# Layernorm, ReLU, graph attention with masked softmax, ELU and residual add

A Trainium2 kernel in raw Bass, and a series of changes to it. Each change is traced through the code, then its result is given.

A prologue normalizes `x`, transposes it through the PE with a ReLU, and forms `hs`, the scores `sc` and the row `s1_bc`, group by group over 8 groups of 4 tiles. The DVE then reduces the score extremes and the column norms of W into `flag`, and `chosen` makes each engine wait on `flag_ready` and load that value. With `general == 0`, four super tiles use factored exponentials split into fp16 halves, with a four-slot `ring`, two `mask` and two `w` buffers, and eight PSUM banks as accumulators. With `general == 1`, 32 row tiles run a plain softmax with its row maximum, keeping scratch in slices of `late` and storing `g_res` from the Pool queue. All ordering between engines and DMAs is by explicit semaphores.

## The reference

~~~python
import numpy as np
import jax
import jax.numpy as jnp
def _softmax(x, axis=-1):
    return jax.nn.softmax(x, axis=axis)
def _gelu(x):
    return jax.nn.gelu(x, approximate=True)
def _silu(x):
    return jax.nn.silu(x)
def _sigmoid(x):
    return jax.nn.sigmoid(x)
def _layernorm(x, axis=-1, eps=1e-05):
    m = jnp.mean(x, axis=axis, keepdims=True)
    v = jnp.var(x, axis=axis, keepdims=True)
    return (x - m) / jnp.sqrt(v + eps)
def _scatter_add(tgt, idx, src, axis=0):
    return tgt.at[idx].add(src)
def _segment_sum(src, seg, n):
    return jax.ops.segment_sum(src, seg, n)
kernel_name = 'mk_adj_preln_d1_adj_r2_e39c36'
def setup_inputs(seed: int=0):
    np.random.seed(seed)
    _w = jnp.asarray
    def _rec_inputs():
        import jax
        import jax.numpy as jnp
        _gk = jax.random.key(seed)
        x = -0.0005207 + 1.001 * jax.random.normal(jax.random.fold_in(_gk, 1), (4096, 128), jnp.float32)
        _w = (1.0 + jnp.arange(4096, dtype=jnp.float32)) ** (-0.5)
        _w = _w / _w.mean()
        _pij = jnp.clip(0.00390625 * _w[:, None] * _w[None, :], 0.0, 1.0)
        _a = jax.random.uniform(jax.random.fold_in(_gk, 2), (4096, 4096)) < _pij
        adj = _a.astype(jnp.int32)
        return (x, adj)
    x, adj = _rec_inputs()
    def _L0_gnn_setup():
        import jax, jax.numpy as jnp
        import numpy as np
        ALPHA = 0.2
        NEG_INF = -9000000000000000.0
        key = jax.random.key(seed)
        k1, k2, k3, k4 = jax.random.split(key, 4)
        N, F_in, F_out = (4096, 128, 128)
        x = jax.random.normal(k1, (N, F_in), dtype=jnp.float32)
        adj = jax.random.randint(k2, (N, N), 0, 2, dtype=jnp.int32)
        W = jax.random.normal(k3, (F_in, F_out), dtype=jnp.float32) * (1.0 / np.sqrt(F_in))
        a = jax.random.normal(k4, (2 * F_out, 1), dtype=jnp.float32) * 0.05
        return {'x': x, 'adj': adj, 'W': W, 'a': a}
    _L0_gnn_all = _L0_gnn_setup()
    _L0_gnn_in = {k: v for k, v in _L0_gnn_all.items() if k in ('W', 'a')}
    del _L0_gnn_all
    return {'x': x, 'adj': adj, 'L0_gnn_W': _L0_gnn_in['W'], 'L0_gnn_a': _L0_gnn_in['a']}
def reference(x, adj, L0_gnn_W, L0_gnn_a):
    import jax
    import jax.numpy as jnp
    def _L0_gnn_ref(x, adj, W, a):
        import jax, jax.numpy as jnp
        import numpy as np
        ALPHA = 0.2
        NEG_INF = -9000000000000000.0
        h = x @ W
        F_out = h.shape[1]
        a1 = a[:F_out, 0]
        a2 = a[F_out:, 0]
        s1 = h @ a1
        s2 = h @ a2
        e = jax.nn.leaky_relu(s1[:, None] + s2[None, :], negative_slope=ALPHA)
        scores = jnp.where(adj > 0, e, NEG_INF)
        attention = jax.nn.softmax(scores, axis=1)
        h_prime = attention @ h
        return jax.nn.elu(h_prime)
    h = jnp.maximum(_layernorm(x, axis=-1), 0.0)
    x = x + _L0_gnn_ref(h, adj, L0_gnn_W, L0_gnn_a)
    return x
_drawn_inputs = setup_inputs
def setup_inputs(seed=0):
    import zlib
    import numpy as np
    out = dict(_drawn_inputs(seed))
    spreads = {}
    factors = {}
    for name, (base, spread) in spreads.items():
        noise = np.random.default_rng([zlib.crc32(name.encode()), seed]).standard_normal(out[name].shape)
        drawn = base * np.exp(spread * noise) if base else spread * noise
        out[name] = jnp.asarray(drawn.astype(out[name].dtype))
    for name, factor in factors.items():
        out[name] = (out[name] * factor).astype(out[name].dtype)
    return out
~~~

## The kernel

This version passes the check below.

~~~python
import concourse.bass as bass
from concourse import mybir
from contextlib import ExitStack
def gat_kernel(nc: bass.Bass, x: bass.AP, adj: bass.AP, adjT: bass.AP, W: bass.AP, wT: bass.AP, a: bass.AP,
               out: bass.AP):
    import math
    fp32 = mybir.dt.float32
    fp16 = mybir.dt.float16
    bf16 = mybir.dt.bfloat16
    i32 = mybir.dt.int32
    ALU = mybir.AluOpType
    ACT = mybir.ActivationFunctionType
    AX = mybir.AxisListType
    P = 128
    N, F = x.shape
    T = N // P
    GT = 4
    G = T // GT
    GC = GT * P
    ST = 8
    S = T // ST
    SC = ST * P
    U = T // GT
    UC = GT * SC
    R = 4
    D = F + 1
    EPS = 1e-5
    SLOPE = 0.2
    NEG = -9000000000000000.0
    LIFT = 2.0 ** 96
    LOGTOP = 12 * math.log(2.0)
    GSCALE = 1024.0
    WINDOW = -100.0
    NORM2_MAX, NORM2_MIN = 30.0, 2.0 ** -8
    TRUNC = 1.0 - 2.0 ** -11
    x_v = x.rearrange("(p t) f -> p t f", p=P)
    out_v = out.rearrange("(p t) f -> p t f", p=P)
    adj_v = adj.rearrange("(p t) n -> t p n", p=P)
    ctx = ExitStack()
    with ctx:
        def sb(name, shape, dt=fp32):
            return ctx.enter_context(nc.sbuf_tensor(name, shape, dt))
        def sem(name):
            return ctx.enter_context(nc.semaphore(name))
        xs = sb("xs", [P, T, F])
        ww = sb("ww", [P, F + 2])
        wT_sb = sb("wT_sb", [P, F])
        a_sb = sb("a_sb", [P, 2])
        wa_bc = sb("wa_bc", [P, P])
        ident = sb("ident", [P, P])
        ones = sb("ones", [P, P])
        bst = sb("bst", [P, T, 6])
        mv = sb("mv", [P, T, 2])
        std = sb("std", [P, T])
        rstd = sb("rstd", [P, T])
        ysum = sb("ysum", [P, G + 1])
        ysum_bc = sb("ysum_bc", [P, P])
        hsum = sb("hsum", [P, F])
        hs = sb("hs", [P, T, D])
        sc = sb("sc", [P, T, 2])
        st = sb("st", [P, 4])
        m5 = sb("m5", [P, 1])
        diag = sb("diag", [4, 4])
        mx = sb("mx", [P, 4])
        bias_cq = sb("bias_cq", [P, 1])
        neg_m2 = sb("neg_m2", [P, 1])
        viol = sb("viol", [P, 4])
        flag = sb("flag", [P, 1], i32)
        sq = sb("sq", [P, F])
        cp = sb("cp", [P, N])
        qf = sb("qf", [P, T])
        qp = sb("qp", [P, T])
        vf = sb("vf", [P, T])
        gf = sb("gf", [P, 2, GT, D])
        gs = sb("gs", [P, T, 2 * D], fp16)
        ring = sb("ring", [P, R, UC], i32)
        mask = sb("mask", [P, 2, UC], bf16)
        w = sb("w", [P, 2, GT, SC])
        xn = w[:, 0, 0, :].rearrange("p (g k f) -> p g k f", g=2, k=GT)
        yT = w[:, 0, 1, :].rearrange("p (g n) -> p g n", g=2)
        zt = sb("zt", [P, ST])
        rt = sb("rt", [P, ST])
        late = sb("late", [P, ST * (2 * D + 2 * F)])
        s1_bc = late[:, 0:N]
        acc = late[:, 0:ST * 2 * D].rearrange("p (k c) -> p k c", k=ST)
        res = late[:, ST * 2 * D:ST * (2 * D + F)].rearrange("p (k c) -> p k c", k=ST)
        en = late[:, ST * (2 * D + F):ST * (2 * D + 2 * F)].rearrange("p (k c) -> p k c", k=ST)
        row_adj = ring[:, 0, :]
        scores = w[:, 0, :, :].rearrange("p b n -> p (b n)")
        penalty = w[:, 1, :, :].rearrange("p b n -> p (b n)")
        scores_t = scores.rearrange("p (q t) -> p t q", t=T)
        s2_bc = cp[:, :]
        s2_bc_t = cp[:, :].rearrange("p (q t) -> p t q", t=T)
        probs_T = late[:, 0:GC]
        g_hp = late[:, GC:GC + F]
        g_en = late[:, GC + F:GC + 2 * F]
        g_res = late[:, GC + 2 * F:GC + 3 * F]
        g_cols = late[:, GC + 3 * F:GC + 3 * F + 4]
        neg_max, den = g_cols[:, 0:1], g_cols[:, 1:2]
        ps = ctx.enter_context(nc.psum_tensor("ps", [P, 8, 512], fp32))
        cp16 = cp[:, :].bitcast(fp16).rearrange("p (n h) -> p n h", h=2)
        qp16 = qp[:, :].bitcast(fp16).rearrange("p (n h) -> p n h", h=2)
        w16 = [[w[:, k, b, :].bitcast(fp16).rearrange("p (n h) -> p n h", h=2) for b in range(GT)] for k in range(2)]
        x_in = [sem(f"x_in{c}") for c in range(4)]
        w_in = sem("w_in")
        adj_in = [sem(f"adj_in{k}") for k in range(R)]
        out_done = sem("out_done")
        ident_zero = sem("ident_zero")
        ident_ready = sem("ident_ready")
        wa_mm = sem("wa_mm")
        ww_ready = sem("ww_ready")
        norm_ready = sem("norm_ready")
        dve_step = sem("dve_step")
        act_step = sem("act_step")
        pool_step = sem("pool_step")
        var_ready = sem("var_ready")
        std_ready = sem("std_ready")
        xn_ready = sem("xn_ready")
        xT_ready = sem("xT_ready")
        yT_ready = sem("yT_ready")
        h_mm = sem("h_mm")
        s1_mm = sem("s1_mm")
        h_ready = sem("h_ready")
        s1_ready = sem("s1_ready")
        ysum_ready = sem("ysum_ready")
        hsum_mm = sem("hsum_mm")
        hsum_ready = sem("hsum_ready")
        st_ready = sem("st_ready")
        st_t = sem("st_t")
        diag_ready = sem("diag_ready")
        mx_mm = sem("mx_mm")
        bias_ready = sem("bias_ready")
        flag_ready = sem("flag_ready")
        v_ready = sem("v_ready")
        qc_hi = sem("qc_hi")
        qc_ready = sem("qc_ready")
        gf_ready = sem("gf_ready")
        g_hi = sem("g_hi")
        g_ready = sem("g_ready")
        mask_ready = sem("mask_ready")
        w_ready = sem("w_ready")
        w_used = sem("w_used")
        acc_done = sem("acc_done")
        evac_a = sem("evac_a")
        evac_d = sem("evac_d")
        t_ready = sem("t_ready")
        r_ready = sem("r_ready")
        hp_ready = sem("hp_ready")
        hz_ready = sem("hz_ready")
        en_ready = sem("en_ready")
        res_ready = sem("res_ready")
        gen_col = sem("gen_col")
        gen_row = sem("gen_row")
        gen_s2 = sem("gen_s2")
        gen_adj = sem("gen_adj")
        gen_step = sem("gen_step")
        gen_scores = sem("gen_scores")
        gen_probs = sem("gen_probs")
        gen_turned = sem("gen_turned")
        gen_copied = sem("gen_copied")
        gen_num = sem("gen_num")
        gen_min = sem("gen_min")
        gen_exp = sem("gen_exp")
        gen_res = sem("gen_res")
        gen_out = sem("gen_out")
        block = ctx.enter_context(nc.Block())
        def chosen(eng):
            eng.wait_ge(flag_ready, 1)
            return eng.value_load(flag[0:1, 0:1], min_val=0, max_val=1)
        @block.sync
        def _(sp):
            for c in range(4):
                sp.dma_start(xs[:, c * 8:(c + 1) * 8, :], x_v[:, c * 8:(c + 1) * 8, :]).then_inc(x_in[c], 16)
            for k in range(R):
                sp.dma_start(ring[:, k, :], adjT[k // U, k % U]).then_inc(adj_in[k], 16)
            adj_units = adjT.rearrange("s u p n -> (s u) p n")
            general = chosen(sp)
            with sp.If(general == 0):
                with sp.Fori(1, S * U // R) as r:
                    for k in range(R):
                        sp.wait_ge(mask_ready, r * R + (k - R + 1))
                        sp.dma_start(ring[:, k, :], adj_units[r * R + k]).then_inc(adj_in[k], 16)
            with sp.If(general == 1):
                for k in range(R):
                    sp.wait_ge(adj_in[k], 16)
                sp.dma_start(row_adj, adj_v[0]).then_inc(gen_adj, 16)
                with sp.Fori(1, T) as t:
                    sp.wait_ge(gen_scores, t)
                    sp.dma_start(row_adj, adj_v[t]).then_inc(gen_adj, 16)
        @block.gpsimd
        def _(pool):
            nc.gpsimd.memset(ones[:, :], 1.0)
            nc.gpsimd.memset(hs[:, :, F:D], 1.0)
            nc.gpsimd.memset(ident[:, :], 0.0).then_inc(ident_zero, 1)
            pool.wait_ge(ident_zero, 1)
            nc.gpsimd.affine_select(out=ident[:, :], in_=ident[:, :], compare_op=ALU.not_equal, fill=1.0,
                                    base=0, pattern=[[-1, P]], channel_multiplier=1).then_inc(ident_ready, 1)
            general = chosen(pool)
            with pool.If(general == 0):
                pool.wait_ge(v_ready, 1)
                for u in range(U):
                    if u >= 2:
                        pool.wait_ge(g_ready, u - 1)
                    for k in range(GT):
                        t = u * GT + k
                        last = nc.gpsimd.tensor_scalar(gf[:, u % 2, k, :], hs[:, t, :], vf[:, t:t + 1], GSCALE,
                                                       ALU.mult, ALU.mult)
                    last.then_inc(gf_ready, 1)
                    pool.wait_ge(g_hi, u + 1)
                    nc.gpsimd.tensor_tensor(gs[:, u * GT:(u + 1) * GT, D:2 * D], gf[:, u % 2, :, :],
                                            gs[:, u * GT:(u + 1) * GT, 0:D], ALU.subtract).then_inc(g_ready, 1)
                with pool.Fori(0, S) as s:
                    pool.wait_ge(res_ready, s + 1)
                    pool.dma_start(out_v[:, bass.ds(s * ST, ST), :], res[:, :, :]).then_inc(out_done, 16)
                pool.wait_ge(out_done, 16 * S)
            with pool.If(general == 1):
                with pool.Fori(0, T) as t:
                    pool.wait_ge(gen_res, t + 1)
                    pool.dma_start(out_v[:, bass.ds(t, 1), :], g_res.unsqueeze(1)).then_inc(gen_out, 16)
                pool.wait_ge(gen_out, 16 * T)
        @block.tensor
        def _(pe):
            pe.wait_ge(w_in, 48)
            nc.tensor.matmul(ps[:, 7, 0:2], wT_sb[:, :], a_sb[:, :], start=True, stop=True).then_inc(wa_mm, 1)
            pe.wait_ge(ident_ready, 1)
            def transposes(g):
                pe.wait_ge(xn_ready, g + 1)
                if g >= 2:
                    pe.wait_ge(yT_ready, g - 1)
                for k in range(GT):
                    last = nc.tensor.transpose(ps[:, g % 2, k * P:(k + 1) * P], xn[:, g % 2, k, :], ident[:, :])
                last.then_inc(xT_ready, 1)
            transposes(0)
            pe.wait_ge(ww_ready, 1)
            for g in range(G):
                if g + 1 < G:
                    transposes(g + 1)
                pe.wait_ge(yT_ready, g + 1)
                if g >= 2:
                    pe.wait_ge(s1_ready, g - 1)
                nc.tensor.matmul(ps[:, 6 + g % 2, :], wa_bc[:, :], yT[:, g % 2, :], start=True,
                                 stop=True).then_inc(s1_mm, 1)
                if g >= 2:
                    pe.wait_ge(h_ready, g - 1)
                for k in range(GT):
                    last = nc.tensor.matmul(ps[:, 2 + 2 * (g % 2) + k // 2, (k % 2) * 256:(k % 2) * 256 + F + 2],
                                            yT[:, g % 2, k * P:(k + 1) * P], ww[:, :], start=True, stop=True)
                last.then_inc(h_mm, 1)
            pe.wait_ge(st_ready, 1)
            pe.wait_ge(norm_ready, 1)
            nc.tensor.transpose(ps[0:4, 0, 0:P], st[:, :], ident[:, :]).then_inc(st_t, 1)
            pe.wait_ge(diag_ready, 1)
            nc.tensor.matmul(ps[:, 1, 0:4], ones[0:4, :], diag[:, :], start=True, stop=True).then_inc(mx_mm, 1)
            pe.wait_ge(ysum_ready, 1)
            pe.wait_ge(s1_ready, G)
            nc.tensor.matmul(ps[:, 7, 0:F], ysum_bc[:, :], ww[:, 0:F], start=True, stop=True).then_inc(hsum_mm, 1)
            pe.wait_ge(hsum_ready, 1)
            pe.wait_ge(h_ready, G)
            pe.wait_ge(bias_ready, 1)
            def super_tile(s, first):
                for u in range(U):
                    if first:
                        pe.wait_ge(g_ready, u + 1)
                    for b in range(GT):
                        pe.wait_ge(w_ready, (s * U + u) * GT + b + 1)
                        jb = u * GT + b
                        for i in range(ST):
                            if jb == 0 and not first:
                                if i % 2 == 0:
                                    pe.wait_ge(evac_a, (s - 1) * 4 + i // 2 + 1)
                                else:
                                    pe.wait_ge(evac_d, (s - 1) * 4 + i // 2 + 1)
                            hi = w16[u % 2][b][:, i * P:(i + 1) * P, 1]
                            lo = w16[u % 2][b][:, i * P:(i + 1) * P, 0]
                            nc.tensor.matmul(ps[:, i, 0:2 * D], hi, gs[:, jb, :], start=(jb == 0), stop=False)
                            last = nc.tensor.matmul(ps[:, i, 0:D], lo, gs[:, jb, 0:D], start=False,
                                                    stop=(jb == T - 1))
                            if jb == T - 1:
                                last.then_inc(acc_done, 1)
                    if u < U - 1:
                        last.then_inc(w_used, 1)
            general = chosen(pe)
            with pe.If(general == 0):
                super_tile(0, True)
                with pe.Fori(1, S) as s:
                    super_tile(s, False)
            with pe.If(general == 1):
                with pe.Fori(0, T) as t:
                    pe.wait_ge(gen_col, t + 1)
                    nc.tensor.matmul(ps[:, 0, 0:P], sq[:, :], ident[:, :], start=True, stop=True).then_inc(gen_row, 1)
                with pe.Fori(0, T) as t:
                    pe.wait_ge(gen_probs, t + 1)
                    for g in range(G):
                        for k in range(GT):
                            last = nc.tensor.transpose(ps[:, 0, k * P:(k + 1) * P], scores_t[:, g * GT + k, :],
                                                       ident[:, :])
                        last.then_inc(gen_turned, 1)
                        pe.wait_ge(gen_copied, t * G + (g + 1))
                        for k in range(GT):
                            j = g * GT + k
                            last = nc.tensor.matmul(ps[:, 1, 0:F], probs_T[:, k * P:(k + 1) * P], hs[:, j, 0:F],
                                                    start=(j == 0), stop=(j == T - 1))
                    last.then_inc(gen_num, 1)
        @block.scalar
        def _(act):
            act.dma_start(wT_sb[:, :], wT).then_inc(w_in, 16)
            act.dma_start(ww[:, 0:F], W).then_inc(w_in, 16)
            act.dma_start(a_sb[:, :], a).then_inc(w_in, 16)
            act.wait_ge(w_in, 48)
            nc.scalar.activation(sq[:, :], wT_sb[:, :], ACT.Square, accum_out=st[:, 3:4]).then_inc(norm_ready, 1)
            def deviations(c):
                act.wait_ge(var_ready, c + 1)
                nc.scalar.activation(std[:, c * 8:(c + 1) * 8], mv[:, c * 8:(c + 1) * 8, 1], ACT.Sqrt,
                                     bias=EPS).then_inc(std_ready, 1)
            deviations(0)
            for c in range(4):
                if c < 3:
                    deviations(c + 1)
                for g in (2 * c, 2 * c + 1):
                    act.wait_ge(xT_ready, g + 1)
                    if g >= 2:
                        act.wait_ge(h_mm, g - 1)
                    nc.scalar.activation(yT[:, g % 2, :], ps[:, g % 2, :], ACT.Relu,
                                         accum_out=ysum[:, g:g + 1]).then_inc(yT_ready, 1)
                    act.wait_ge(s1_mm, g + 1)
                    nc.scalar.copy(s1_bc[:, g * GC:(g + 1) * GC], ps[:, 6 + g % 2, :]).then_inc(s1_ready, 1)
            act.wait_ge(bias_ready, 1)
            act.wait_ge(s1_ready, G)
            nc.scalar.activation(vf[:, :], sc[:, :, 1], ACT.Exp, bias=neg_m2[:, :]).then_inc(v_ready, 1)
            nc.scalar.activation(qf[:, :], sc[:, :, 1], ACT.Exp, bias=bias_cq[:, :],
                                 scale=SLOPE - 1.0).then_inc(act_step, 1)
            act.wait_ge(act_step, 1)
            nc.scalar.mul(qp16[:, :, 1], qf[:, :], TRUNC).then_inc(qc_hi, 1)
            for s in range(S):
                nc.scalar.activation(s1_bc[:, s * SC:(s + 1) * SC], s1_bc[:, s * SC:(s + 1) * SC], ACT.Exp,
                                     bias=bias_cq[:, :], scale=1.0 - SLOPE).then_inc(act_step, 1)
                act.wait_ge(act_step, s + 2)
                nc.scalar.mul(cp16[:, s * SC:(s + 1) * SC, 1], s1_bc[:, s * SC:(s + 1) * SC],
                              TRUNC).then_inc(qc_hi, 1)
            def g_high(u):
                act.wait_ge(gf_ready, u + 1)
                nc.scalar.copy(gs[:, u * GT:(u + 1) * GT, 0:D], gf[:, u % 2, :, :]).then_inc(g_hi, 1)
            def finish(s):
                for i in range(0, ST, 2):
                    act.wait_ge(acc_done, s * ST + i + 1)
                    nc.scalar.copy(acc[:, i, :], ps[:, i, 0:2 * D]).then_inc(evac_a, 1)
                act.wait_ge(r_ready, s + 1)
                for i in range(ST):
                    last = nc.scalar.mul(en[:, i, :], acc[:, i, 0:F], rt[:, i:i + 1])
                last.then_inc(hp_ready, 1)
                act.wait_ge(hz_ready, s + 1)
                nc.scalar.activation(en[:, :, :], en[:, :, :], ACT.Exp).then_inc(en_ready, 1)
            def units(s, first):
                for u in range(U):
                    if first:
                        g_high(u)
                    act.wait_ge(adj_in[u % R], 16 * (s * (U // R) + u // R + 1))
                    if not (first and u < 2):
                        act.wait_ge(w_ready, (s * U + u - 1) * GT)
                    nc.scalar.activation(mask[:, u % 2, :], ring[:, u % R, :], ACT.Relu,
                                         scale=LIFT).then_inc(mask_ready, 1)
                    if u == 1 and not first:
                        finish(s - 1)
            general = chosen(act)
            with act.If(general == 0):
                units(0, True)
                with act.Fori(1, S) as s:
                    units(s, False)
                finish(S - 1)
            with act.If(general == 1):
                with act.Fori(0, T) as t:
                    act.wait_ge(gen_scores, t + 1)
                    nc.scalar.activation(scores, scores, ACT.Exp, bias=neg_max, accum_out=den).then_inc(gen_probs, 1)
                    for g in range(G):
                        act.wait_ge(gen_turned, t * G + (g + 1))
                        nc.scalar.copy(probs_T, ps[:, 0, :]).then_inc(gen_copied, 1)
                    act.wait_ge(gen_min, t + 1)
                    nc.scalar.activation(g_en, g_en, ACT.Exp).then_inc(gen_exp, 1)
        @block.vector
        def _(dve):
            steps = [0]
            def step(ins):
                steps[0] += 1
                ins.then_inc(dve_step, 1)
                dve.wait_ge(dve_step, steps[0])
            dve.wait_ge(wa_mm, 1)
            step(nc.vector.tensor_copy(ww[:, F:F + 2], ps[:, 7, 0:2]))
            nc.vector.tensor_copy(wa_bc[:, :], ww[:, F:F + 1].to_broadcast([P, P])).then_inc(ww_ready, 1)
            def stats(c):
                dve.wait_ge(x_in[c], 16)
                for t in range(c * 8, c * 8 + 8):
                    last = nc.vector.bn_stats(bst[:, t, :], xs[:, t, :])
                step(last)
                for t in range(c * 8, c * 8 + 8):
                    last = nc.vector.bn_aggr(mv[:, t, :], bst[:, t, :])
                last.then_inc(var_ready, 1)
            def evac_h(g):
                dve.wait_ge(h_mm, g + 1)
                v = ps[:, 2 + 2 * (g % 2):4 + 2 * (g % 2), :].rearrange("p b (k c) -> p (b k) c", k=2)
                nc.vector.tensor_copy(hs[:, g * GT:(g + 1) * GT, 0:F], v[:, :, 0:F])
                nc.vector.tensor_copy(sc[:, g * GT:(g + 1) * GT, :], v[:, :, F:F + 2]).then_inc(h_ready, 1)
            stats(0)
            for c in range(4):
                if c < 3:
                    stats(c + 1)
                dve.wait_ge(std_ready, c + 1)
                step(nc.vector.reciprocal(rstd[:, c * 8:(c + 1) * 8], std[:, c * 8:(c + 1) * 8]))
                for g in (2 * c, 2 * c + 1):
                    if g >= 2:
                        dve.wait_ge(xT_ready, g - 1)
                    for k in range(GT):
                        t = g * GT + k
                        last = nc.vector.tensor_scalar(xn[:, g % 2, k, :], xs[:, t, :], mv[:, t, 0:1],
                                                       rstd[:, t:t + 1], ALU.subtract, ALU.mult)
                    last.then_inc(xn_ready, 1)
                    if g >= 1:
                        evac_h(g - 1)
            evac_h(G - 1)
            dve.wait_ge(h_ready, G)
            nc.vector.reduce_max(st[:, 0:2], sc[:, :, :].rearrange("p t c -> p c t"), AX.X)
            step(nc.vector.tensor_reduce(m5[:, :], sc[:, :, 1], AX.X, ALU.min))
            nc.vector.tensor_scalar(st[:, 2:3], m5[:, :], -1.0, None, ALU.mult).then_inc(st_ready, 1)
            dve.wait_ge(st_t, 1)
            step(nc.vector.reduce_max(m5[0:4, :], ps[0:4, 0, 0:P], AX.X))
            nc.vector.tensor_scalar(diag[:, :], ident[0:4, 0:4], m5[0:4, :], None, ALU.mult).then_inc(diag_ready, 1)
            dve.wait_ge(mx_mm, 1)
            step(nc.vector.tensor_copy(mx[:, :], ps[:, 1, 0:4]))
            step(nc.vector.tensor_tensor(viol[:, 0:1], mx[:, 0:1], mx[:, 2:3], ALU.max))
            nc.vector.tensor_scalar(bias_cq[:, :], viol[:, 0:1], SLOPE - 1.0, LOGTOP, ALU.mult, ALU.add)
            nc.vector.tensor_scalar(neg_m2[:, :], mx[:, 1:2], -1.0, None, ALU.mult).then_inc(bias_ready, 1)
            step(nc.vector.tensor_tensor(viol[:, 1:2], viol[:, 0:1], mx[:, 1:2], ALU.add))
            nc.vector.tensor_scalar(viol[:, 1:2], viol[:, 1:2], 1.0 - SLOPE, -WINDOW, ALU.mult, ALU.add)
            nc.vector.tensor_scalar(viol[:, 2:3], mx[:, 3:4], -NORM2_MAX, None, ALU.add)
            step(nc.vector.tensor_scalar(viol[:, 3:4], mx[:, 3:4], -1.0, NORM2_MIN, ALU.mult, ALU.add))
            step(nc.vector.reduce_max(m5[:, :], viol[:, 1:4], AX.X))
            nc.vector.tensor_scalar(flag[:, :], m5[:, :], 0.0, None, ALU.is_gt).then_inc(flag_ready, 1)
            dve.wait_ge(yT_ready, G)
            step(nc.vector.reduce_sum(ysum[:, G:G + 1], ysum[:, 0:G], AX.X))
            nc.vector.tensor_copy(ysum_bc[:, :], ysum[:, G:G + 1].to_broadcast([P, P])).then_inc(ysum_ready, 1)
            dve.wait_ge(qc_hi, 1)
            nc.vector.tensor_tensor(qp16[:, :, 0], qf[:, :], qp16[:, :, 1], ALU.subtract)
            dve.wait_ge(hsum_mm, 1)
            nc.vector.tensor_scalar(hsum[:, :], ps[:, 7, 0:F], 1.0 / N, None, ALU.mult).then_inc(hsum_ready, 1)
            for s in range(S):
                dve.wait_ge(qc_hi, s + 2)
                nc.vector.tensor_tensor(cp16[:, s * SC:(s + 1) * SC, 0], s1_bc[:, s * SC:(s + 1) * SC],
                                        cp16[:, s * SC:(s + 1) * SC, 1], ALU.subtract).then_inc(qc_ready, 1)
            dve.wait_ge(qc_ready, S)
            def evacuate(s):
                for i in range(1, ST, 2):
                    dve.wait_ge(acc_done, s * ST + i + 1)
                    nc.vector.tensor_copy(acc[:, i, :], ps[:, i, 0:2 * D]).then_inc(evac_d, 1)
            def finish(s):
                dve.wait_ge(evac_a, (s + 1) * 4)
                dve.wait_ge(evac_d, (s + 1) * 4)
                nc.vector.tensor_tensor(acc[:, :, 0:D], acc[:, :, 0:D], acc[:, :, D:2 * D],
                                        ALU.add).then_inc(t_ready, 1)
                dve.wait_ge(t_ready, 5 * s + 1)
                nc.vector.tensor_scalar(zt[:, :], acc[:, :, F], 0.0, None, ALU.is_equal).then_inc(t_ready, 1)
                dve.wait_ge(t_ready, 5 * s + 2)
                nc.vector.tensor_tensor(rt[:, :], acc[:, :, F], zt[:, :], ALU.add).then_inc(t_ready, 1)
                dve.wait_ge(t_ready, 5 * s + 3)
                nc.vector.reciprocal(rt[:, :], rt[:, :]).then_inc(r_ready, 1)
                dve.wait_ge(hp_ready, s + 1)
                for i in range(ST):
                    last = nc.vector.scalar_tensor_tensor(acc[:, i, 0:F], hsum[:, :], zt[:, i:i + 1], en[:, i, :],
                                                          ALU.mult, ALU.add)
                last.then_inc(t_ready, 1)
                dve.wait_ge(t_ready, 5 * s + 4)
                nc.vector.tensor_scalar(en[:, :, :], acc[:, :, 0:F], 0.0, None, ALU.min).then_inc(hz_ready, 1)
                dve.wait_ge(en_ready, s + 1)
                nc.vector.scalar_tensor_tensor(acc[:, :, 0:F], acc[:, :, 0:F], 0.0, en[:, :, :], ALU.max,
                                               ALU.add).then_inc(t_ready, 1)
                dve.wait_ge(t_ready, 5 * s + 5)
                nc.vector.scalar_tensor_tensor(res[:, :, :], acc[:, :, 0:F], -1.0, xs[:, bass.ds(s * ST, ST), :],
                                               ALU.add, ALU.add).then_inc(res_ready, 1)
            def units(s, first):
                for u in range(U):
                    dve.wait_ge(mask_ready, s * U + u + 1)
                    if u >= 2:
                        dve.wait_ge(w_used, s * (U - 1) + (u - 1))
                    elif not first and u == 0:
                        dve.wait_ge(w_used, s * (U - 1))
                    elif not first:
                        dve.wait_ge(acc_done, s * ST)
                    for b in range(GT):
                        t = u * GT + b
                        nc.vector.scalar_tensor_tensor(
                            w[:, u % 2, b, :], cp[:, bass.ds(s * SC, SC)], qp[:, t:t + 1],
                            mask[:, u % 2, b * SC:(b + 1) * SC], ALU.max, ALU.min).then_inc(w_ready, 1)
                    if not first and u == 0:
                        evacuate(s - 1)
                    if not first and u == 1:
                        finish(s - 1)
                    if not first and u == U - 1:
                        dve.wait_ge(out_done, 16 * s)
            general = chosen(dve)
            with dve.If(general == 0):
                units(0, True)
                with dve.Fori(1, S) as s:
                    units(s, False)
                evacuate(S - 1)
                finish(S - 1)
            with dve.If(general == 1):
                with dve.Fori(0, T) as t:
                    nc.vector.tensor_copy(sq[:, :], sc[:, bass.ds(t, 1), 1].to_broadcast([P, P])).then_inc(gen_col, 1)
                    dve.wait_ge(gen_row, t + 1)
                    nc.vector.tensor_copy(s2_bc_t[:, bass.ds(t, 1), :],
                                          ps[:, 0, 0:P].unsqueeze(1)).then_inc(gen_s2, 1)
                    dve.wait_ge(gen_s2, t + 1)
                STEPS = 7
                def row_tile(t, first):
                    done = [0]
                    def gstep(ins):
                        done[0] += 1
                        ins.then_inc(gen_step, 1)
                        dve.wait_ge(gen_step, t * STEPS + done[0])
                    dve.wait_ge(gen_adj, 16 * (t + 1))
                    nc.vector.tensor_scalar(penalty, row_adj, 0.0, NEG, ALU.is_le, ALU.mult)
                    gstep(nc.vector.tensor_scalar(scores, s2_bc, sc[:, bass.ds(t, 1), 0], None, ALU.add))
                    gstep(nc.vector.scalar_tensor_tensor(scores, scores, SLOPE, scores, ALU.mult, ALU.max))
                    gstep(nc.vector.tensor_tensor(scores, scores, penalty, ALU.add))
                    gstep(nc.vector.reduce_max(g_cols[:, 2:3], scores, AX.X))
                    nc.vector.tensor_scalar(neg_max, g_cols[:, 2:3], -1.0, None, ALU.mult).then_inc(gen_scores, 1)
                    dve.wait_ge(gen_probs, t + 1)
                    gstep(nc.vector.reciprocal(g_cols[:, 3:4], den))
                    dve.wait_ge(gen_num, t + 1)
                    if not first:
                        dve.wait_ge(gen_out, 16 * t)
                    gstep(nc.vector.tensor_scalar(g_hp, ps[:, 1, 0:F], g_cols[:, 3:4], None, ALU.mult))
                    nc.vector.tensor_scalar(g_en, g_hp, 0.0, None, ALU.min).then_inc(gen_min, 1)
                    dve.wait_ge(gen_exp, t + 1)
                    gstep(nc.vector.scalar_tensor_tensor(g_hp, g_hp, 0.0, g_en, ALU.max, ALU.add))
                    nc.vector.scalar_tensor_tensor(g_res.unsqueeze(1), g_hp.unsqueeze(1), -1.0,
                                                   xs[:, bass.ds(t, 1), :], ALU.add, ALU.add).then_inc(gen_res, 1)
                row_tile(0, True)
                with dve.Fori(1, T) as t:
                    row_tile(t, False)
    return nc
def kernel(x, adj, L0_gnn_W, L0_gnn_a):
    import numpy as _np
    import concourse.bacc as _bacc
    from concourse import mybir as _mybir
    from concourse.bass_utils import run_bass_kernel_spmd as _run
    nc = _bacc.Bacc("TRN2", target_bir_lowering=False, num_devices=1)
    x, adj, W, a = (_np.asarray(v) for v in (x, adj, L0_gnn_W, L0_gnn_a))
    blocks = adj.reshape(128, 4, 8, 128, 8, 4).transpose(1, 4, 3, 5, 2, 0).reshape(4, 8, 128, 4096)
    arrays = {
        "x": _np.ascontiguousarray(x),
        "adj": _np.ascontiguousarray(adj),
        "adjT": _np.ascontiguousarray(blocks),
        "W": _np.ascontiguousarray(W),
        "wT": _np.ascontiguousarray(W.T),
        "a": _np.ascontiguousarray(a.reshape(2, 128).T),
    }
    args = [nc.dram_tensor(f"in_{n}", v.shape, _mybir.dt.from_np(v.dtype), kind="ExternalInput").ap()
            for n, v in arrays.items()]
    args.append(nc.dram_tensor("out", x.shape, _mybir.dt.float32, kind="ExternalOutput").ap())
    gat_kernel(nc, *args)
    r = _run(nc, [{f"in_{n}": v for n, v in arrays.items()}], core_ids=[0])
    return r.results[0]["out"]
~~~

## The check

Each version is built for the chip and then run in the instruction-level simulator with its race detector on. The run must end, and the outputs must be finite and agree with the reference within bounds. A version can fail by a data race (a PSUM bank conflict among them), a semaphore race, a deadlock, NaN or inf, wrong values, a read of memory that it has not written, or a refusal by the build. The simulator fills memory that was never written with NaN and refuses most reads of bytes that still belong to an earlier tile.

## Change 1, to the kernel above

~~~diff
--- before.py
+++ after.py
@@ -30,7 +30,7 @@
     LIFT = 2.0 ** 96
     LOGTOP = 12 * math.log(2.0)
     GSCALE = 1024.0
-    WINDOW = -100.0
+    WINDOW = 6.0
     NORM2_MAX, NORM2_MIN = 30.0, 2.0 ** -8
     TRUNC = 1.0 - 2.0 ** -11
     x_v = x.rearrange("(p t) f -> p t f", p=P)
@@ -508,8 +508,8 @@
                     nc.vector.tensor_copy(s2_bc_t[:, bass.ds(t, 1), :],
                                           ps[:, 0, 0:P].unsqueeze(1)).then_inc(gen_s2, 1)
                     dve.wait_ge(gen_s2, t + 1)
-                STEPS = 7
-                def row_tile(t, first):
+                with dve.Fori(0, T) as t:
+                    STEPS = 7
                     done = [0]
                     def gstep(ins):
                         done[0] += 1
@@ -525,17 +525,12 @@
                     dve.wait_ge(gen_probs, t + 1)
                     gstep(nc.vector.reciprocal(g_cols[:, 3:4], den))
                     dve.wait_ge(gen_num, t + 1)
-                    if not first:
-                        dve.wait_ge(gen_out, 16 * t)
                     gstep(nc.vector.tensor_scalar(g_hp, ps[:, 1, 0:F], g_cols[:, 3:4], None, ALU.mult))
                     nc.vector.tensor_scalar(g_en, g_hp, 0.0, None, ALU.min).then_inc(gen_min, 1)
                     dve.wait_ge(gen_exp, t + 1)
                     gstep(nc.vector.scalar_tensor_tensor(g_hp, g_hp, 0.0, g_en, ALU.max, ALU.add))
                     nc.vector.scalar_tensor_tensor(g_res.unsqueeze(1), g_hp.unsqueeze(1), -1.0,
                                                    xs[:, bass.ds(t, 1), :], ALU.add, ALU.add).then_inc(gen_res, 1)
-                row_tile(0, True)
-                with dve.Fori(1, T) as t:
-                    row_tile(t, False)
     return nc
 def kernel(x, adj, L0_gnn_W, L0_gnn_a):
     import numpy as _np
~~~

The change raises `WINDOW` from -100.0 to 6.0 and folds `row_tile` into one `Fori` over all `T` tiles, without the wait on `gen_out`. Two things are to be checked: whether the `general == 0` branches give correct results on every engine when the checked inputs set `flag` to 0, and whether no executed path rewrites `g_res` before the store that reads it has finished.

`viol[:, 1:2]` is 0.8 times the sum of `viol[:, 0:1]` and `mx[:, 1:2]`, plus `-WINDOW`, so a sum below 7.5 makes it negative. The entries of W @ a1 and W @ a2 spread by 0.05. Over 128 rectified unit normals a score spreads by about 0.33, the extremes of 4096 nodes lie near 1.2, and the sum is near 2.5. The columns of W have squared norm near 1, between 2^-8 and 30. `flag` is 0 and all five engines take `general == 0`.

There `w` holds the larger of exp(0.8 s1) and exp(-0.8 s2), and `gf` carries exp(s2). Their product is exp of the leaky score up to a row factor, which the denominator column cancels. `w_used` and `acc_done` guard `w`, `w_ready` guards `mask`, and `mask_ready` guards `ring`.

`g_res` is written under `dve.If(general == 1)` and stored under `pool.If(general == 1)`; neither runs. The executed store reads `res`, and `dve.wait_ge(out_done, 16 * s)` closes iteration s, so `finish(s)` rewrites `res` after s full stores.

Verdict: it passes the check.

Result: the version passed the check.

## Change 2, on top of change 1

~~~diff
--- before.py
+++ after.py
@@ -30,7 +30,7 @@
     LIFT = 2.0 ** 96
     LOGTOP = 12 * math.log(2.0)
     GSCALE = 1024.0
-    WINDOW = 6.0
+    WINDOW = -100.0
     NORM2_MAX, NORM2_MIN = 30.0, 2.0 ** -8
     TRUNC = 1.0 - 2.0 ** -11
     x_v = x.rearrange("(p t) f -> p t f", p=P)
~~~

The change sets `WINDOW` back to -100.0 and keeps the single DVE loop over `T` tiles that has no wait on `gen_out`. Two things are to be checked: whether `flag` comes out as a value whose branch is fully synchronized for the checked inputs, and whether the store of `g_res` for one tile has finished before the DVE writes `g_res` for the next.

`viol[:, 0:1]` is the larger of max s1 and -min s2, and `mx[:, 1:2]` is max s2. Their sum is at least max s2 - min s2, which is not negative. `-WINDOW` is 100, so `viol[:, 1:2]` is at least 100 and `flag` is 1. Every engine takes `general == 1`, and its loop over 32 tiles is what runs.

For tile 0 the DVE writes `g_res` and raises `gen_res` to 1. Pool passes `pool.wait_ge(gen_res, t + 1)` and issues the store, which adds 16 to `gen_out` on completion. The DMA page of the Trainium skill says only the full 16 shows that the transfer has finished.

In tile 1 the DVE waits on `gen_adj` 32, its own `gen_step`, `gen_probs` 2, `gen_num` 2 and `gen_exp` 2. Those come from SP's loads, the DVE, ACT and PE, whose loops do not wait on `gen_out`. The remaining `gen_out` wait is Pool's own, for 512 after its loop. The tile 1 write of `g_res`, in `late`, is therefore unordered against the tile 0 store still reading it: a data race.

Verdict: it fails with a data race.

Result: the version failed with a data race.

~~~text
RaceCondition: Single-core race (core 0)
WRITE(late) without proper synchronization with prior op READ(late) that updates gen_out to 16, but this WRITE only waited on gen_out >= 0. The prior op is SDMA packets on SWDGE queue 0 (qPoolDynamic) engines 0,1,2,3,4,5,6,7,8,9,10,11,12,13,14,15 (#0 on engine 0).
Prior Instruction I-250 :  PL DMACopy out=[dt.float32@out_set:R[Pool_tmp_248][[4096, 128], [1, 128]], R64[Pool_bcreg1_lo:Pool_bcreg1_hi]] in=[dt.float32@late_set+768:[[4112, 128], [1, 128]], R64[Pool_bcreg1_lo:Pool_bcreg1_hi]] queue=qPoolDynamic mode=Copy oob_is_err=True cce_op=AluOpType.bypass single_packet=False ant_dge_precooked=False  update:S[gen_out]+=16
[cut]
~~~

## Change 3, on top of change 1

~~~diff
--- before.py
+++ after.py
@@ -361,21 +361,10 @@
                                          scale=LIFT).then_inc(mask_ready, 1)
                     if u == 1 and not first:
                         finish(s - 1)
-            general = chosen(act)
-            with act.If(general == 0):
-                units(0, True)
-                with act.Fori(1, S) as s:
-                    units(s, False)
-                finish(S - 1)
-            with act.If(general == 1):
-                with act.Fori(0, T) as t:
-                    act.wait_ge(gen_scores, t + 1)
-                    nc.scalar.activation(scores, scores, ACT.Exp, bias=neg_max, accum_out=den).then_inc(gen_probs, 1)
-                    for g in range(G):
-                        act.wait_ge(gen_turned, t * G + (g + 1))
-                        nc.scalar.copy(probs_T, ps[:, 0, :]).then_inc(gen_copied, 1)
-                    act.wait_ge(gen_min, t + 1)
-                    nc.scalar.activation(g_en, g_en, ACT.Exp).then_inc(gen_exp, 1)
+            units(0, True)
+            with act.Fori(1, S) as s:
+                units(s, False)
+            finish(S - 1)
         @block.vector
         def _(dve):
             steps = [0]
~~~

The change removes the scalar engine's `chosen(act)` and its `general == 1` branch, so that engine always runs `units` and `finish`. Two things are to be checked: whether `flag` is 0 for the checked inputs, so that the other engines take the branch matching the scalar engine's, and whether the remaining waits order `units(0, True)` after all it depends on without the wait on `flag_ready`.

With `WINDOW = 6.0`, `viol[:, 1:2]` is positive only when `viol[:, 0:1]` plus `mx[:, 1:2]` exceeds 7.5. Scores of the checked inputs spread by about 0.33, their extremes over 4096 nodes lie near 1.2, and the sum is near 2.5. The squared column norms of W, near 1, lie inside 2^-8 to 30. `flag` is 0, so SP, Pool, PE and DVE take `general == 0`, the partner of `units` and `finish`.

`units(0, True)` opens with `g_high(0)`, which waits for `gf_ready` 1. Pool raises it after `chosen(pool)`, hence after `flag_ready`, and after `v_ready`. The scalar engine is thus still held behind the flag.

The mask passes for u below 4 then wait for `adj_in[u % R]` at 16, raised by ring loads SP issues before its own `chosen(sp)`; those from u = 4 wait for 32, raised by loads in SP's `general == 0` branch. All write `mask`, a buffer of its own. `finish` writes `acc`, which overlays `s1_bc` in `late`, after `acc_done`. That follows PE's wait on `w_ready`, which the DVE raises only past `dve.wait_ge(qc_ready, S)`, when every read of `s1_bc` is done.

Verdict: it passes the check.

Result: the version passed the check.
